# A change to a kernel

A Trainium2 kernel in raw Bass. Each change is traced through the code before it is run; then its result is given, and at the end why.

## The inputs

From the reference program:

~~~python
kernel_name = 'mk_xattn_ffn_d1_seqx_r8_f8f17d'
~~~

The reference program's inputs, by name, type and shape:

~~~text
x: float32 [2, 256, 256]
ctx_512: float32 [2, 512, 64]
L0_xattn_Wq: float32 [2048, 256]
L0_xattn_w_kc_q: float32 [16, 128, 192]
L0_xattn_w_kc_kv: float32 [16, 128, 64]
L0_xattn_W_qr: float32 [16, 192, 64]
L0_xattn_W_kr: float32 [16, 64, 64]
L0_xattn_Wo: float32 [256, 2048]
L0_ffn_gate_weight: float32 [32, 256]
L0_ffn_e_score_correction_bias: float32 [32]
L0_ffn_w1: float32 [32, 128, 256]
L0_ffn_w3: float32 [32, 128, 256]
L0_ffn_w2: float32 [32, 256, 128]
L0_ffn_ws1: float32 [128, 256]
L0_ffn_ws3: float32 [128, 256]
L0_ffn_ws2: float32 [256, 128]
~~~

## The kernel

This version passes the check below. Parts that the changes do not touch are left out, as marked.

~~~python
from contextlib import ExitStack
import numpy as np
import concourse.bass as bass
from concourse import mybir
ALU = mybir.AluOpType
ACT = mybir.ActivationFunctionType
AX = mybir.AxisListType
F32 = mybir.dt.float32
F32R = mybir.dt.float32r
U32 = mybir.dt.uint32
P = 128
B, S, D = 2, 256, 256
L, DC = 512, 64
H, K, R, CQ = 16, 128, 64, 192
T = B * S
TT = T // P
ND = D // P
LC = L // P
HALF = CQ // 2
E, G, GE, TOPG, TOPK, I = 32, 4, 8, 2, 4, 128
SCALE = 2.5
EPS = 1e-5
HG = 4
NG = H // HG
NCH = HG * HALF // P
NPG = HG // 2
NP = H // 2
COMBOS = ((0, 0), (1, 0), (1, 1), (2, 1))
NCO = len(COMBOS)
WM = HG * (D + CQ)
WG = NCO * 2 * P + NPG * P
WN = HG * (DC + D)
WGRP = WM + WG + WN
ORDER = ("M0", "M1", "M2", "G0", "G1", "M3", "A0", "B0", "A1", "B1", "N0", "N1",
         "A2", "B2", "R3", "P3")
USES = len(ORDER)
TILES = H * B * (S // P)
TPG = TILES // NG
WE = 2 * ND * I + D
NX = E + 1
RAW = 2 * WGRP // WE
SPL_M, SPL = 3, 5
AHEAD = 3
ROPE_V = 2
LOOK = 3
CB_PE = 2
CBR = 6
def build(nc, x, ctx_kv, w_attn, w_gate, gate_bias, w_exp, rope_q, rope_kv, ident_in, iota_in, c_dram, out):
    with ExitStack() as stack:
        def sb(name, shape, dt=F32):
            return stack.enter_context(nc.sbuf_tensor(name, shape, dt))
        def sem(name):
            return stack.enter_context(nc.semaphore(name))
        x_sb = sb("x_sb", [P, TT, D])
        xn = sb("xn", [P, TT, D])
        xnT = sb("xnT", [P, 2, ND, T], F32R)
        wring = sb("wring", [P, 2 * WGRP])
        msplit = sb("msplit", [P, SPL_M * 2 * WE], F32R)
        gmat = sb("gmat", [P, 2, NCO, P])
        nmat = sb("nmat", [P, NP, D])
        rope = sb("rope", [P, NCH, 4, S])
        abuf = sb("abuf", [P, 2, 2, T])
        rtmp = sb("rtmp", [P, 6, T])
        roped = sb("roped", [P, NCH, 2, T])
        qsp = sb("qsp", [P, 4, 2, T], F32R)
        kdup = sb("kdup", [P, 2, B * L], F32R)
        kvs = sb("kvs", [P, B * LC, P], F32R)
        prob = sb("prob", [P, 3, L])
        pT = sb("pT", [P, 2, 2, LC, S], F32R)
        ctmp = sb("ctmp", [P, 2, S])
        ctT = sb("ctT", [P, NP, T])
# ... lines 72 to 91 left out
        gidxf = sb("gidxf", [P, TT, 8])
        gmask = sb("gmask", [P, TT, G])
        masked = sb("masked", [P, TT, E])
        etop = sb("etop", [P, TT, 8])
        eidx = sb("eidx", [P, TT, 8], U32)
        eidxf = sb("eidxf", [P, TT, 8])
        emask = sb("emask", [P, TT, E])
        esel = sb("esel", [P, TT, E])
        wsum = sb("wsum", [P, TT, 3])
        comb = sb("comb", [P, TT, E])
        combT = prob[0:E, 2, :]
        epsc = sb("epsc", [P, 1])
        warm = sb("warm", [P, 2])
        bank = [stack.enter_context(nc.psum_tensor(f"bank{i}", [P, 512], F32)) for i in range(8)]
        work = bank[0:2]
        s_ps = bank[2:5]
        t_ps = bank[5:7]
        pv_ps = bank[7]
        h_ps = bank[0:4]
        r_ps = bank[3:5]
        cb_ps = bank[4]
        o_ps = bank[0:2]
        acc_ps = bank[5:7]
        g_ps = bank[7]
        def half_of(g):
            return (g % 2) * WGRP
        def wq(g, i, dc):
            a = half_of(g) + i * D + dc * P
            return wring[:, a:a + P]
        def wkcq(g, i):
            a = half_of(g) + HG * D + i * CQ
            return wring[:, a:a + CQ]
        def wqrT(g, m, ab):
            a = half_of(g) + WM + (m * 2 + ab) * P
            return wring[:, a:a + P]
        def wkrT(g, j):
            a = half_of(g) + WM + NCO * 2 * P + j * P
            return wring[:, a:a + P]
        def wkv(g, i):
            a = half_of(g) + WM + WG + i * DC
            return wring[:, a:a + DC]
        def woT(g, i):
            a = half_of(g) + WM + WG + HG * DC + i * D
            return wring[:, a:a + D]
        qsp_flat = qsp[:, :, :, :].rearrange("p a b t -> p (a b t)")
        m_v = msplit[:, 0:2 * ND * 2 * HG * HALF].rearrange("p (s d a n) -> p s d a n", s=2, d=ND, a=2)
        w_slots = [t.rearrange("p (s n) -> p s n", s=2) for t in
                   [msplit[:, r * 2 * WE:(r + 1) * 2 * WE] for r in range(SPL_M)] +
                   [qsp_flat[:, r * 2 * WE:(r + 1) * 2 * WE] for r in range(SPL - SPL_M)]]
        raw_v = wring[:, 0:RAW * WE].rearrange("p (r n) -> p r n", r=RAW)
        roped_flat = roped[:, :, :, :].rearrange("p c a t -> p (c a) t")
        pT_flat = pT[:, :, :, :, :].rearrange("p s b c q -> p (s b) (c q)")
        eq_v = prob[:, 0, :]
        probs = [prob[:, 0, :], prob[:, 1, :], prob[:, 2, :], xn[:, 0:2, :].rearrange("p t d -> p (t d)")]
        xT_f = abuf[:, :, :, 0:P]
        xn_out = [prob[:, 0, :], prob[:, 1, :]]
        def f(ap):
            return ap.bitcast(F32)
        d_x = sem("d_x"); d_kv = sem("d_kv"); d_const = sem("d_const"); d_rope = sem("d_rope"); d_gate = sem("d_gate")
        d_wm = [sem(f"d_wm{i}") for i in range(2)]
        d_wg = [sem(f"d_wg{i}") for i in range(2)]
        d_wn = [sem(f"d_wn{i}") for i in range(2)]
        d_raw = [sem(f"d_raw{i}") for i in range(RAW)]
        d_ct = sem("d_ct"); d_cb = [sem(f"d_cb{i}") for i in range(CBR)]
        d_out = sem("d_out")
        chain_v = sem("chain_v")
        chain_p = sem("chain_p")
        ln_std = sem("ln_std"); ln_mv = sem("ln_mv"); ln_xn = sem("ln_xn")
        kv_roped = sem("kv_roped"); kv_split = sem("kv_split")
        xT_mm = sem("xT_mm"); xT_hi = sem("xT_hi"); xT_lo = sem("xT_lo")
        kT_mm = sem("kT_mm"); kT_hi = sem("kT_hi"); kT_lo = sem("kT_lo")
        wk_full = sem("wk_full"); wk_out = sem("wk_out"); m_lo = sem("m_lo")
        rope_a = sem("rope_a"); rope_p = sem("rope_p")
        q_lo = sem("q_lo")
        s_mm = sem("s_mm"); s_max = sem("s_max"); s_exp = sem("s_exp"); s_inv = sem("s_inv"); s_norm = sem("s_norm")
        t_mm = sem("t_mm"); t_hi = sem("t_hi"); t_lo = sem("t_lo")
        pv_mm = sem("pv_mm"); c_half = sem("c_half"); c_sum = sem("c_sum")
        o_mm = sem("o_mm"); x1_done = sem("x1_done"); x1_stat = sem("x1_stat"); x2_std = sem("x2_std"); x2_mv = sem("x2_mv"); x2_n = sem("x2_n")
        y_mm = sem("y_mm"); y_f = sem("y_f"); y_hi = sem("y_hi"); y_lo = sem("y_lo")
        lg_mm = sem("lg_mm"); lg_sc = sem("lg_sc"); cmb = sem("cmb"); ct_mm = sem("ct_mm"); ct_sb = sem("ct_sb")
        cb_mm = sem("cb_mm"); cb_sb = sem("cb_sb"); wx_hi = sem("wx_hi"); wx_lo = sem("wx_lo")
        h1_mm = sem("h1_mm"); h3_mm = sem("h3_mm"); silu = sem("silu"); sw = sem("sw"); gated = sem("gated")
        g_hi = sem("g_hi"); g_lo = sem("g_lo"); w2_mm = sem("w2_mm"); fin = [sem(f"fin{i}") for i in range(ND)]
        STEADY = {0: "M0 M1", 1: "M2 G0", 2: "G1 M3", 3: "A0", 4: "B0", 5: "A1", 6: "B1", 7: "N0 N1", 8: "A2", 9: "B2",
                  10: "R0 R1", 11: "R2", 12: "R3", 13: "P0", 14: "P1", 15: "P2 P3"}
        PLAN = [
            {0: "-P0 -P1", 1: "-P2 -P3", 2: "M0 M1", 3: "M2 G0", 4: "G1 M3", 5: "A0", 6: "B0", 7: "A1", 8: "B1 N0 N1",
             9: "A2", 10: "B2", 11: "R0 R1", 12: "R2 R3", 13: "P0", 14: "P1 P2", 15: "P3"},
            STEADY,
            STEADY,
            {2: "O0", 4: "O1", 6: "O2", 8: "O3", 10: "O4", 11: "O5", 14: "O6"},
        ]
        def steps(t):
            g = t // TPG
            for s in PLAN[g].get(t % TPG, "").split():
                yield (g, s[1], int(s[2])) if s[0] == "-" else (g + 1, s[0], int(s[1]))
        PROLOGUE = [(0, s[0], int(s[1])) for s in "A0 B0 A1 B1 N0 N1 A2 B2 R0 R1 R2 R3".split()]
        def use(g, kind, i):
            return USES * g + ORDER.index(f"{kind}{i}")
        N_DONE = [use(g, "N", 1) + 1 for g in range(NG)]
        Q_DONE = [use(g, "B", 2) + 1 for g in range(NG)]
        block = stack.enter_context(nc.Block())
        def rope_half(eng, link, n, c, ab):
            own, other = abuf[:, n % 2, ab, :], abuf[:, n % 2, 1 - ab, :]
            cos = rope[:, c, 2 * ab, :].unsqueeze(1).to_broadcast([P, B, S])
            sin = rope[:, c, 2 * ab + 1, :].unsqueeze(1).to_broadcast([P, B, S])
            t0, t1 = rtmp[:, 2 * ab, :], rtmp[:, 2 * ab + 1, :]
            eng.tensor_tensor(t0.rearrange("p (b s) -> p b s", b=B), own.rearrange("p (b s) -> p b s", b=B), cos, ALU.mult)
            link(eng.tensor_tensor(t1.rearrange("p (b s) -> p b s", b=B), other.rearrange("p (b s) -> p b s", b=B), sin,
                                   ALU.mult))
            return eng.tensor_tensor(roped[:, c, ab, :], t0, t1, ALU.add)
        @block.sync
        def _(sp):
            sp.dma_start(x_sb[:, :, :], x).then_inc(d_x, 16)
            sp.dma_start(ident[:, :], ident_in).then_inc(d_const, 16)
            def load_group(g, part):
                a, n, s = {"m": (0, WM, d_wm), "g": (WM, WG, d_wg), "n": (WM + WG, WN, d_wn)}[part]
                sp.dma_start(wring[:, half_of(g) + a:half_of(g) + a + n], w_attn[g, :, a:a + n]).then_inc(s[g % 2], 16)
            load_group(0, "m")
            sp.dma_start(kv[:, :, :], ctx_kv).then_inc(d_kv, 16)
            sp.dma_start(kvtab[:, :, :, :], rope_kv).then_inc(d_kv, 16)
            sp.dma_start(rope[:, :, :, :], rope_q).then_inc(d_rope, 16)
            load_group(0, "g")
            load_group(0, "n")
            for part in "mgn":
                load_group(1, part)
            sp.dma_start(gateT[:, :, :], w_gate).then_inc(d_gate, 16)
            sp.dma_start(bias[:, :], gate_bias).then_inc(d_gate, 16)
            sp.dma_start(iota[:, :], iota_in).then_inc(d_gate, 16)
            for g in range(2, NG):
                sp.wait_ge(wk_full, N_DONE[g - 2])
                for part in "mgn":
                    load_group(g, part)
            def load_cb(e):
                if e < E:
                    sp.wait_ge(sw, e - CBR + 1)
                    sp.dma_start(roped_flat[:, e % CBR, :], c_dram[e:e + 1, :].to_broadcast([P, T])) \
                      .then_inc(d_cb[e % CBR], 16)
            for n in range(NX):
                if n < RAW:
                    last = NG - 2 if (n + 1) * WE <= WGRP else NG - 1
                    sp.wait_ge(wk_full, N_DONE[last])
                else:
                    sp.wait_ge(wx_lo, n - RAW + 1)
                sp.dma_start(raw_v[:, n % RAW, :], w_exp[n]).then_inc(d_raw[n % RAW], 16)
                if n == RAW - 1:
                    sp.wait_ge(ct_sb, 1)
                    sp.dma_start(c_dram, combT).then_inc(d_ct, 16)
                    sp.wait_ge(d_ct, 16)
                    for e in range(CB_PE, CBR):
                        sp.dma_start(roped_flat[:, e, :], c_dram[e:e + 1, :].to_broadcast([P, T])).then_inc(d_cb[e], 16)
                if n >= RAW:
                    load_cb(n - RAW + CBR)
            for e in range(NX - RAW + CBR, E):
                load_cb(e)
            for dc in range(ND):
                sp.wait_ge(fin[dc], 1)
                sp.dma_start(out[dc * P:(dc + 1) * P, :], xn_out[dc]).then_inc(d_out, 16)
            sp.wait_ge(d_out, 16 * ND)
        @block.tensor
        def _(pe):
            def split3(out_ap, a_hi, a_lo, b_hi, b_lo, first, last):
                pe.matmul(out_ap, a_hi, b_hi, start=first, stop=False)
                pe.matmul(out_ap, a_hi, b_lo, start=False, stop=False)
                return pe.matmul(out_ap, a_lo, b_hi, start=False, stop=last)
            def bank_free(u):
                if u >= 2:
                    g, k = divmod(u - 2, USES)
                    if ORDER[k][0] == "M":
                        pe.wait_ge(m_lo, HG * g + int(ORDER[k][1]) + 1)
                    elif ORDER[k][0] in "RP":
                        pe.wait_ge(q_lo, NPG * g + "RP".index(ORDER[k][0]) + 1)
                    else:
                        pe.wait_ge(wk_out, u - 1)
            def step(g, kind, i):
                if kind in "MGABN":
                    u = use(g, kind, i)
                    bank_free(u)
                if kind == "M":
                    pe.wait_ge(d_wm[g % 2], 16 * (g // 2 + 1))
                    for dc in range(ND):
                        mm = pe.matmul(work[u % 2][:, dc * CQ:(dc + 1) * CQ], wq(g, i, dc), wkcq(g, i),
                                       start=True, stop=True)
                    mm.then_inc(wk_full, 1)
                elif kind == "G":
                    pe.wait_ge(d_wg[g % 2], 16 * (g // 2 + 1))
                    for m, (_, j) in enumerate(COMBOS):
                        mm = pe.matmul(work[u % 2][:, m * P:(m + 1) * P], wqrT(g, m, i), wkrT(g, j),
                                       start=True, stop=True)
                    mm.then_inc(wk_full, 1)
                elif kind == "N":
                    pe.wait_ge(d_wn[g % 2], 16 * (g // 2 + 1))
                    for k in range(2):
                        mm = pe.matmul(work[u % 2][k * DC:(k + 1) * DC, 0:D], wkv(g, 2 * i + k), woT(g, 2 * i + k),
                                       start=True, stop=True)
                    mm.then_inc(wk_full, 1)
                elif kind in "AB":
                    ab = "AB".index(kind)
                    pe.wait_ge(m_lo, HG * g + i + 2)
                    if g == 0:
                        pe.wait_ge(xT_lo, ND)
                    for dc in range(ND):
                        cols = slice(i * P, (i + 1) * P)
                        mm = split3(work[u % 2][:, :], m_v[:, 0, dc, ab, cols], m_v[:, 1, dc, ab, cols],
                                    xnT[:, 0, dc, :], xnT[:, 1, dc, :], dc == 0, dc == ND - 1)
                    mm.then_inc(wk_full, 1)
                elif kind in "RP":
                    j = "RP".index(kind)
                    c, ab = j + i // 2, i % 2
                    u = use(g, kind, 3)
                    if i == 0:
                        bank_free(u)
                        pe.wait_ge(wk_out, use(g, "G", 1) + 1)
                    if ab == 0:
                        pe.wait_ge(rope_p, NCH * g + c + 1)
                        if g < ROPE_V:
                            pe.wait_ge(rope_a, NCH * g + c + 1)
                    mm = pe.matmul(work[u % 2][:, :], gmat[:, ab, COMBOS.index((c, j)), :], roped[:, c, ab, :],
                                   start=(i == 0), stop=(i == 3))
                    if i == 3:
                        mm.then_inc(wk_full, 1)
                else:
                    pe.wait_ge(wk_out, USES * NG)
                    pe.wait_ge(c_sum, 4 * i + 4)
                    for tt in range(TT):
                        mm = pe.matmul(o_ps[tt // 2][:, (tt % 2) * D:(tt % 2 + 1) * D], ctT[:, i, tt * P:(tt + 1) * P],
                                       nmat[:, i, :], start=(i == 0 and tt % 2 == 0), stop=(i == NP - 1 and tt % 2 == 1),
                                       skip_group_check=True)
                    if i == NP - 1:
                        mm.then_inc(o_mm, 1)
            def scores(t):
                h, b, st = t // 4, (t // 2) % 2, t % 2
                pe.wait_ge(q_lo, h // 2 + 1)
                if t == 0:
                    pe.wait_ge(kT_lo, 2)
                if t >= 3:
                    pe.wait_ge(s_exp, t - 2)
                q = qsp[:, (h // 2) % 4, h % 2, b * S + st * P:b * S + (st + 1) * P]
                pe.matmul(s_ps[t % 3][:, :], q, kdup[:, 0, b * L:(b + 1) * L], start=True, stop=False)
                pe.matmul(s_ps[t % 3][:, :], q, kdup[:, 1, b * L:(b + 1) * L], start=False, stop=True) \
                  .then_inc(s_mm, 1)
            def transposes(t):
                pe.wait_ge(s_norm, t + 1)
                if t >= 2:
                    pe.wait_ge(t_lo, t - 1)
                for lc in range(LC):
                    mm = pe.transpose(t_ps[t % 2][:, lc * P:(lc + 1) * P], probs[t % 4][:, lc * P:(lc + 1) * P],
                                      ident[:, :])
                mm.then_inc(t_mm, 1)
            def attend(hb):
                b = hb % 2
                pe.wait_ge(t_lo, 2 * hb + 2)
                if hb == 0:
                    pe.wait_ge(kv_split, 2)
                if hb >= 1:
                    pe.wait_ge(c_sum, hb)
                for n in range(2 * LC):
                    lc, hl = n // 2, n % 2
                    mm = pe.matmul(pv_ps[:, b * S:(b + 1) * S], kvs[:, b * LC + lc, :], pT[:, hl, hb % 2, lc, :],
                                   start=(n == 0), stop=(n == 2 * LC - 1))
                mm.then_inc(pv_mm, 1)
            pe.wait_ge(d_const, 16)
            for i in range(3):
                step(0, "M", i)
            for tt in range(TT):
                pe.wait_ge(ln_xn, tt + 1)
                for dc in range(ND):
                    mm = pe.transpose(t_ps[dc][:, tt * P:(tt + 1) * P], xn[:, tt, dc * P:(dc + 1) * P], ident[:, :])
            mm.then_inc(xT_mm, 1)
            for i in range(2):
                step(0, "G", i)
            step(0, "M", 3)
            step(*PROLOGUE[0])
            pe.wait_ge(kv_roped, 1)
            for n in range(B * LC):
                mm = pe.transpose(s_ps[n // LC][:, (n % LC) * P:(n % LC + 1) * P],
                                  kvr[:, n, :, :].rearrange("p a c -> p (a c)"), ident[:, :])
            mm.then_inc(kT_mm, 1)
            for s in PROLOGUE[1:]:
                step(*s)
            pe.wait_ge(kT_lo, 2)
            for t in range(LOOK):
                scores(t)
            for t in range(TILES):
                if t + LOOK < TILES:
                    scores(t + LOOK)
                for s in steps(t):
                    step(*s)
                transposes(t)
                if t % 2 == 1 and t >= 3:
                    attend((t - 3) // 2)
            attend(TILES // 2 - 1)
            step(NG, "O", NP - 1)
            def rows_T(tt):
                pe.wait_ge(x2_n, tt + 1)
                if tt >= 2:
                    pe.wait_ge(y_lo, tt - 1)
                for dc in range(ND):
                    mm = pe.transpose(r_ps[tt % 2][:, dc * P:(dc + 1) * P], xn[:, tt, dc * P:(dc + 1) * P], ident[:, :])
                mm.then_inc(y_mm, 1)
            def seed(tt):
                pe.wait_ge(x1_done, tt + 1)
                for dc in range(ND):
                    pe.matmul(acc_ps[dc][:, tt * P:(tt + 1) * P], x_sb[:, tt, dc * P:(dc + 1) * P], ident[:, :],
                              start=(tt == 0), stop=False, skip_group_check=True)
            def logits(tt):
                pe.wait_ge(y_f, tt + 1)
                for dc in range(ND):
                    mm = pe.matmul(g_ps[:, tt * E:(tt + 1) * E], xT_f[:, tt % 2, dc, :], gateT[:, dc, :],
                                   start=(dc == 0), stop=(dc == ND - 1))
                mm.then_inc(lg_mm, 1)
            def expert_in(n):
                if n >= 2:
                    pe.wait_ge(gated, n - 1)
                pe.wait_ge(wx_lo, n + 1)
                for w, signal in ((0, h1_mm), (1, h3_mm)):
                    for dc in range(ND):
                        a = (w * ND + dc) * I
                        mm = split3(h_ps[2 * (n % 2) + w][:, :], w_slots[n % SPL][:, 0, a:a + I], w_slots[n % SPL][:, 1, a:a + I],
                                    xnT[:, 0, dc, :], xnT[:, 1, dc, :], dc == 0, dc == ND - 1)
                    mm.then_inc(signal, 1)
            def expert_out(n):
                pe.wait_ge(g_lo, n + 1)
                for dc in range(ND):
                    a = 2 * ND * I + dc * P
                    w_hi, w_lo = w_slots[n % SPL][:, 0, a:a + P], w_slots[n % SPL][:, 1, a:a + P]
                    gh, gl = pT_flat[:, n % 2, 0:T], pT_flat[:, 2 + n % 2, 0:T]
                    for k, (wp, gp) in enumerate(((w_hi, gh), (w_hi, gl), (w_lo, gh))):
                        mm = pe.matmul(acc_ps[dc][:, :], wp, gp, start=False, stop=(n == NX - 1 and k == 2),
                                       skip_group_check=True)
                mm.then_inc(w2_mm, 1)
# ... lines 423 to 449 left out
        def _(act):
            act.wait_ge(ln_mv, TT)
            act.activation(std[:, 0:TT, 0], mv[:, 0:TT, 1], ACT.Sqrt, bias=epsc[:, :]).then_inc(ln_std, 1)
            act.activation(warm[:, 0:1], epsc[:, :], ACT.Exp)
            def step(g, kind, i):
                if kind in "MGABN":
                    u = use(g, kind, i)
                    act.wait_ge(wk_full, u + 1)
                if kind == "M":
                    if g >= 1:
                        act.wait_ge(wk_full, Q_DONE[g - 1])
                    act.copy(m_v[:, 0, :, :, i * HALF:(i + 1) * HALF],
                             work[u % 2][:, 0:ND * CQ].rearrange("p (d a n) -> p d a n", d=ND, a=2)).then_inc(wk_out, 1)
                elif kind == "G":
                    if g >= 1:
                        act.wait_ge(wk_full, use(g - 1, "P", 3) + 1)
                    act.copy(gmat[:, i, :, :].rearrange("p m n -> p (m n)"), work[u % 2][:, :]).then_inc(wk_out, 1)
                elif kind == "N":
                    act.copy(nmat[:, NPG * g + i, :], work[u % 2][:, 0:D]).then_inc(wk_out, 1)
                elif kind in "AB":
                    n = NCH * g + i
                    if n >= 2:
                        act.wait_ge(rope_p, n - 1)
                        if (n - 2) // NCH < ROPE_V:
                            act.wait_ge(rope_a, n - 1)
                    act.copy(abuf[:, n % 2, "AB".index(kind), :], work[u % 2][:, :]).then_inc(wk_out, 1)
                elif kind in "RP" and i == 3:
                    p = NPG * g + "RP".index(kind)
                    u = use(g, kind, 3)
                    act.wait_ge(wk_full, u + 1)
                    if p >= 4:
                        act.wait_ge(s_mm, 8 * (p - 3))
                    act.copy(qsp[0:R, p % 4, 0, :], work[u % 2][0:R, :])
                    act.copy(qsp[R:P, p % 4, 1, :], work[u % 2][R:P, :]).then_inc(wk_out, 1)
            def exps(t):
                act.wait_ge(s_max, t + 1)
                if t >= 4:
                    act.wait_ge(t_mm, t - 3)
                act.activation(probs[t % 4], s_ps[t % 3][:, :], ACT.Exp, bias=nmax[:, t:t + 1],
                               accum_out=psum_e[:, t:t + 1]).then_inc(s_exp, 1)
            def prob_hi(t):
                hb = t // 2
                act.wait_ge(t_mm, t + 1)
                if hb >= 2:
                    act.wait_ge(pv_mm, hb - 1)
                act.copy(pT[:, 0, hb % 2, :, (t % 2) * P:(t % 2 + 1) * P],
                         t_ps[t % 2][:, :].rearrange("p (c q) -> p c q", c=LC)).then_inc(t_hi, 1)
            def ctx_half(hb):
                h, b = divmod(hb, 2)
                act.wait_ge(pv_mm, hb + 1)
                if hb >= 2:
                    act.wait_ge(c_sum, hb - 1)
                dst, src = (0, DC) if h % 2 == 0 else (DC, 0)
                act.copy(ctmp[dst:dst + DC, hb % 2, :], pv_ps[src:src + DC, b * S:(b + 1) * S]).then_inc(c_half, 1)
            for i in range(3):
                step(0, "M", i)
            act.wait_ge(xT_mm, 1)
            for dc in range(ND):
                act.copy(xnT[:, 0, dc, :], t_ps[dc][:, :]).then_inc(xT_hi, 1)
            for i in range(2):
                step(0, "G", i)
            step(0, "M", 3)
            step(*PROLOGUE[0])
            act.wait_ge(kT_mm, 1)
            for n in range(2):
                act.copy(kdup[:, 0, n * L:(n + 1) * L], s_ps[n][:, :]).then_inc(kT_hi, 1)
            for s in PROLOGUE[1:]:
                step(*s)
            for t in range(LOOK):
                exps(t)
            for t in range(TILES):
                if t + LOOK < TILES:
                    exps(t + LOOK)
                for s in steps(t):
                    step(*s)
                prob_hi(t)
                if t % 2 == 0 and t >= 4:
                    ctx_half((t - 4) // 2)
            ctx_half(TILES // 2 - 2)
            ctx_half(TILES // 2 - 1)
            act.wait_ge(x2_mv, TT)
            act.activation(std[:, TT:2 * TT, 0], mv[:, TT:2 * TT, 1], ACT.Sqrt, bias=epsc[:, :]).then_inc(x2_std, 1)
            act.activation(warm[:, 1:2], epsc[:, :], ACT.Sigmoid)
            for tt in range(TT):
                act.wait_ge(y_mm, tt + 1)
                if tt >= 2:
                    act.wait_ge(lg_mm, tt - 1)
                ps = r_ps[tt % 2][:, 0:ND * P].rearrange("p (d q) -> p d q", d=ND)
                act.copy(xT_f[:, tt % 2, :, :], ps).then_inc(y_f, 1)
                act.copy(xnT[:, 0, :, tt * P:(tt + 1) * P], ps).then_inc(y_hi, 1)
            act.wait_ge(lg_mm, TT)
            act.activation(sc[:, :, :].rearrange("p t e -> p (t e)"), g_ps[:, 0:TT * E], ACT.Sigmoid).then_inc(lg_sc, 1)
            def silus(n):
                act.wait_ge(h1_mm, n + 1)
                if n >= 2:
                    act.wait_ge(sw, n - 2)
                    act.wait_ge(gated, n - 1)
                act.activation(rtmp[:, n % 2, :], h_ps[2 * (n % 2)][:, :], ACT.Silu).then_inc(silu, 1)
            def gate_hi(n):
                act.wait_ge(gated, n + 1)
                if n >= 2:
                    act.wait_ge(w2_mm, n - 1)
                act.copy(pT_flat[:, n % 2, 0:T], rtmp[:, 4 + n % 2, :]).then_inc(g_hi, 1)
# ... lines 553 to 567 left out
        def _(dve):
            links = [0]
            def link(ins):
                links[0] += 1
                ins.then_inc(chain_v, 1)
                dve.wait_ge(chain_v, links[0])
            def norm_rows(o, got, signal):
                dve.wait_ge(got, 1)
                link(dve.reciprocal(rstd[:, o:o + TT, 0], std[:, o:o + TT, 0]))
                for tt in range(TT):
                    dve.tensor_scalar(xn[:, tt, :], x_sb[:, tt, :], mv[:, o + tt, 0:1], rstd[:, o + tt, :],
                                      ALU.subtract, ALU.mult).then_inc(signal, 1)
# ... lines 580 to 587 left out
            norm_rows(0, ln_std, ln_xn)
            def step(g, kind, i):
                if kind == "M":
                    u = use(g, kind, i)
                    dve.wait_ge(wk_out, u + 1)
                    dve.tensor_tensor(m_v[:, 1, :, :, i * HALF:(i + 1) * HALF],
                                      work[u % 2][:, 0:ND * CQ].rearrange("p (d a n) -> p d a n", d=ND, a=2),
                                      f(m_v[:, 0, :, :, i * HALF:(i + 1) * HALF]), ALU.subtract).then_inc(m_lo, 1)
                elif kind == "B" and g < ROPE_V:
                    n = NCH * g + i
                    dve.wait_ge(wk_out, use(g, "B", i) + 1)
                    if g >= 1:
                        dve.wait_ge(wk_full, use(g - 1, "RPP"[i], 3) + 1)
                    rope_half(dve, link, n, i, 0).then_inc(rope_a, 1)
                    dve.wait_ge(rope_a, n + 1)
                elif kind in "RP" and i == 3:
                    p = NPG * g + "RP".index(kind)
                    u = use(g, kind, 3)
                    dve.wait_ge(wk_out, u + 1)
                    dve.tensor_tensor(qsp[R:P, p % 4, 0, :], work[u % 2][0:R, :], f(qsp[0:R, p % 4, 0, :]), ALU.subtract)
                    dve.tensor_tensor(qsp[0:R, p % 4, 1, :], work[u % 2][R:P, :], f(qsp[R:P, p % 4, 1, :]), ALU.subtract) \
                       .then_inc(q_lo, 1)
            def row_max(t):
                dve.wait_ge(s_mm, t + 1)
                dve.tensor_reduce(nmax[:, t:t + 1], s_ps[t % 3][:, :], AX.X, ALU.max, negate=True).then_inc(s_max, 1)
            def inverse(t):
                dve.wait_ge(s_exp, t + 1)
                dve.reciprocal(rsum[:, t:t + 1], psum_e[:, t:t + 1]).then_inc(s_inv, 1)
            def normalise(t):
                dve.wait_ge(s_inv, t + 1)
                dve.tensor_scalar(probs[t % 4], probs[t % 4], rsum[:, t:t + 1], None, ALU.mult).then_inc(s_norm, 1)
            def prob_lo(t):
                hb, q = t // 2, slice((t % 2) * P, (t % 2 + 1) * P)
                dve.wait_ge(t_hi, t + 1)
                dve.tensor_tensor(pT[:, 1, hb % 2, :, q], t_ps[t % 2][:, :].rearrange("p (c q) -> p c q", c=LC),
                                  f(pT[:, 0, hb % 2, :, q]), ALU.subtract).then_inc(t_lo, 1)
            def ctx_sum(hb):
                h, b = divmod(hb, 2)
                dve.wait_ge(c_half, hb + 1)
                r = (h % 2) * DC
                dve.tensor_tensor(ctT[r:r + DC, h // 2, b * S:(b + 1) * S], pv_ps[r:r + DC, b * S:(b + 1) * S],
                                  ctmp[r:r + DC, hb % 2, :], ALU.add).then_inc(c_sum, 1)
            for i in range(3):
                step(0, "M", i)
            for dc in range(ND):
                dve.wait_ge(xT_hi, dc + 1)
                dve.tensor_tensor(xnT[:, 1, dc, :], t_ps[dc][:, :], f(xnT[:, 0, dc, :]), ALU.subtract).then_inc(xT_lo, 1)
            step(0, "M", 3)
            dve.wait_ge(kv_roped, 1)
            dve.tensor_copy(kvs[:, :, 0:DC], kvr[:, :, 0, :]).then_inc(kv_split, 1)
            dve.wait_ge(kv_split, 1)
            dve.tensor_tensor(kvs[:, :, DC:P], kvr[:, :, 0, :], f(kvs[:, :, 0:DC]), ALU.subtract).then_inc(kv_split, 1)
            dve.wait_ge(d_rope, 16)
            step(*PROLOGUE[0])
            for n in range(2):
                dve.wait_ge(kT_hi, n + 1)
                dve.tensor_tensor(kdup[:, 1, n * L:(n + 1) * L], s_ps[n][:, :], f(kdup[:, 0, n * L:(n + 1) * L]),
                                  ALU.subtract).then_inc(kT_lo, 1)
            for s in PROLOGUE[1:]:
                step(*s)
            for t in range(LOOK):
                row_max(t)
            inverse(0)
            normalise(0)
            for t in range(TILES):
                if t + 1 < TILES:
                    inverse(t + 1)
                if t + LOOK < TILES:
                    row_max(t + LOOK)
                if t + 1 < TILES:
                    normalise(t + 1)
                if t >= 1:
                    prob_lo(t - 1)
                for s in steps(t):
                    step(*s)
                if t % 2 == 0 and t >= 4:
                    ctx_sum((t - 4) // 2)
            prob_lo(TILES - 1)
            ctx_sum(TILES // 2 - 2)
            ctx_sum(TILES // 2 - 1)
            def weight_hi(n):
                dve.wait_ge(d_raw[n % RAW], 16 * (n // RAW + 1))
                if n >= SPL:
                    dve.wait_ge(w2_mm, n - SPL + 1)
                dve.tensor_copy(w_slots[n % SPL][:, 0, :], raw_v[:, n % RAW, :]).then_inc(wx_hi, 1)
            for tt in range(TT):
# ... lines 674 to 734 left out
            def gate(n):
                dve.wait_ge(h3_mm, n + 1)
                if n >= 1:
                    dve.wait_ge(sw, n)
                else:
                    dve.wait_ge(silu, 1)
                s = rtmp[:, 2 + n % 2, :] if n >= 1 else rtmp[:, 0, :]
                if n >= 2:
                    dve.wait_ge(g_hi, n - 1)
                    dve.wait_ge(g_lo, n - 1)
                dve.tensor_tensor(rtmp[:, 4 + n % 2, :], h_ps[2 * (n % 2) + 1][:, :], s, ALU.mult).then_inc(gated, 1)
            def gate_lo(n):
                dve.wait_ge(g_hi, n + 1)
                dve.tensor_tensor(pT_flat[:, 2 + n % 2, 0:T], rtmp[:, 4 + n % 2, :], f(pT_flat[:, n % 2, 0:T]),
                                  ALU.subtract).then_inc(g_lo, 1)
# ... lines 750 to 760 left out
        def _(pool):
            links = [0]
            def link(ins):
                links[0] += 1
                ins.then_inc(chain_p, 1)
                pool.wait_ge(chain_p, links[0])
# ... lines 767 to 775 left out
            def ropes(g, c):
                n = NCH * g + c
                pool.wait_ge(wk_out, use(g, "B", c) + 1)
                if g >= 1:
                    pool.wait_ge(wk_full, use(g - 1, "RPP"[c], 3) + 1)
                if g >= ROPE_V:
                    if g == ROPE_V and c == 0:
                        pool.wait_ge(rope_a, NCH * ROPE_V)
                    link(rope_half(pool, link, n, c, 0))
                rope_half(pool, link, n, c, 1).then_inc(rope_p, 1)
                pool.wait_ge(rope_p, n + 1)
            def weight_lo(n):
                if n < SPL_M:
                    pool.wait_ge(d_raw[n], 16)
                    if n == 0:
                        pool.wait_ge(wk_full, Q_DONE[NG - 1])
                    link(pool.tensor_copy(w_slots[n][:, 0, :], raw_v[:, n, :]))
                else:
                    pool.wait_ge(wx_hi, n - SPL_M + 1)
                pool.tensor_tensor(w_slots[n % SPL][:, 1, :], raw_v[:, n % RAW, :], f(w_slots[n % SPL][:, 0, :]),
                                   ALU.subtract).then_inc(wx_lo, 1)
            def weigh(n):
                pool.wait_ge(silu, n + 1)
                e = n - 1
                if e < CB_PE:
                    pool.wait_ge(cb_sb, e + 1)
                else:
                    pool.wait_ge(d_cb[e % CBR], 16 * (e // CBR + (e % CBR >= CB_PE)))
                if n >= 3:
                    pool.wait_ge(gated, n - 1)
                pool.tensor_tensor(rtmp[:, 2 + n % 2, :], rtmp[:, n % 2, :], roped_flat[:, e % CBR, :], ALU.mult) \
                    .then_inc(sw, 1)
            pool.wait_ge(d_rope, 16)
            for g in range(NG):
                for c in range(NCH):
                    ropes(g, c)
            for n in range(SPL_M + 1):
                weight_lo(n)
            for n in range(1, NX):
                weigh(n)
                if n + AHEAD < NX:
                    weight_lo(n + AHEAD)
def rope_tables(length, dim):
    inv = (np.float32(1.0) / np.float32(10000.0) ** (np.arange(0, dim, 2, dtype=np.float32) / np.float32(dim)))
    f = np.arange(length, dtype=np.float32)[:, None] * inv.astype(np.float32)[None, :]
    return np.repeat(np.sin(f), 2, axis=-1), np.repeat(np.cos(f), 2, axis=-1)
def kernel(x, ctx_512, L0_xattn_Wq, L0_xattn_w_kc_q, L0_xattn_w_kc_kv, L0_xattn_W_qr, L0_xattn_W_kr, L0_xattn_Wo,
           L0_ffn_gate_weight, L0_ffn_e_score_correction_bias, L0_ffn_w1, L0_ffn_w3, L0_ffn_w2, L0_ffn_ws1,
           L0_ffn_ws3, L0_ffn_ws2):
    import concourse.bacc as bacc
    from concourse.bass_utils import run_bass_kernel_spmd
    a = np.asarray
    c = np.ascontiguousarray
    f32 = np.float32
    x_l = c(a(x).reshape(TT, P, D).transpose(1, 0, 2))
    kv_l = c(a(ctx_512).reshape(B * LC, P, DC).transpose(1, 0, 2))
    w_attn = np.zeros((NG, P, WGRP), f32)
    wq = a(L0_xattn_Wq).reshape(NG, HG, K, D)
    w_attn[:, :, 0:HG * D] = wq.transpose(0, 2, 1, 3).reshape(NG, K, HG * D)
    w_attn[:, :, HG * D:WM] = a(L0_xattn_w_kc_q).reshape(NG, HG, K, CQ).transpose(0, 2, 1, 3).reshape(NG, K, HG * CQ)
    wqr, wkr = a(L0_xattn_W_qr), a(L0_xattn_W_kr)
    for g in range(NG):
        for m, (ch, j) in enumerate(COMBOS):
            for i in range(2):
                head = 2 * j + i
                lo, hi = max(ch * P, head * HALF), min((ch + 1) * P, (head + 1) * HALF)
                if lo >= hi:
                    continue
                for ab in range(2):
                    col = WM + (m * 2 + ab) * P + lo - ch * P
                    q0 = ab * HALF + lo - head * HALF
                    w_attn[g, i * R:(i + 1) * R, col:col + hi - lo] = wqr[g * HG + head, q0:q0 + hi - lo, :].T
        for j in range(NPG):
            for i in range(2):
                col = WM + NCO * 2 * P + j * P + i * DC
                w_attn[g, i * R:(i + 1) * R, col:col + DC] = wkr[g * HG + 2 * j + i].T
    o = WM + WG
    w_attn[:, :, o:o + HG * DC] = a(L0_xattn_w_kc_kv).reshape(NG, HG, K, DC).transpose(0, 2, 1, 3).reshape(NG, K, HG * DC)
    w_attn[:, :, o + HG * DC:] = a(L0_xattn_Wo).T.reshape(NG, HG, K, D).transpose(0, 2, 1, 3).reshape(NG, K, HG * D)
    gate_l = c(a(L0_ffn_gate_weight).T.reshape(ND, P, E).transpose(1, 0, 2))
    bias_l = c(np.broadcast_to(a(L0_ffn_e_score_correction_bias), (P, E)))
    w1 = np.concatenate([a(L0_ffn_ws1)[None], a(L0_ffn_w1)])
    w3 = np.concatenate([a(L0_ffn_ws3)[None], a(L0_ffn_w3)])
    w2 = np.concatenate([a(L0_ffn_ws2)[None], a(L0_ffn_w2)])
    w_exp = np.concatenate([w.transpose(0, 2, 1).reshape(NX, ND, P, I).transpose(0, 2, 1, 3).reshape(NX, P, ND * I)
                            for w in (w1, w3)] + [w2.transpose(0, 2, 1)], axis=2)
    sin_q, cos_q = rope_tables(S, CQ)
    rope_q = np.zeros((P, NCH, 4, S), f32)
    for ch in range(NCH):
        i = (ch * P + np.arange(P)) % HALF
        rope_q[:, ch, 0], rope_q[:, ch, 1] = cos_q.T[i], -sin_q.T[i]
        rope_q[:, ch, 2], rope_q[:, ch, 3] = cos_q.T[i + HALF], sin_q.T[i + HALF]
    sin_k, cos_k = rope_tables(L, DC)
    sign = np.where(np.arange(DC) < DC // 2, f32(-1), f32(1))
    rope_kv = c(np.stack([cos_k, sin_k * sign], 1).reshape(LC, P, 2, DC).transpose(1, 0, 2, 3).astype(f32))
    ident = np.eye(P, dtype=f32)
    iota = c(np.broadcast_to(np.arange(E, dtype=f32), (P, E)))
    nc = bacc.Bacc("TRN2", target_bir_lowering=False, num_devices=1)
    arrays = {"x": x_l, "ctx_kv": kv_l, "w_attn": w_attn, "w_gate": gate_l, "gate_bias": bias_l, "w_exp": c(w_exp),
              "rope_q": rope_q, "rope_kv": rope_kv, "ident": ident, "iota": iota}
    aps = [nc.dram_tensor(f"in_{n}", v.shape, mybir.dt.from_np(v.dtype), kind="ExternalInput").ap()
           for n, v in arrays.items()]
    c_dram = nc.dram_tensor("combine_scratch", (E, T), F32, kind="Internal").ap()
    out = nc.dram_tensor("out_T", (D, T), F32, kind="ExternalOutput").ap()
    build(nc, *aps, c_dram, out)
    r = run_bass_kernel_spmd(nc, [{f"in_{n}": v for n, v in arrays.items()}], core_ids=[0])
    return r.results[0]["out_T"].T.reshape(B, S, D)
~~~

## The check

Each version is built for the chip and then run in the instruction-level simulator with its race detector on. The run must end, and the outputs must be finite and agree with the reference within bounds. A version can fail by a data race, a semaphore race, a deadlock, NaN or inf, wrong values, a read of memory that it has not written, or a refusal by the build. The simulator fills memory that was never written with NaN and refuses most reads of bytes that still belong to an earlier tile.

## Change 1, to the kernel above

~~~diff
--- before.py
+++ after.py
@@ -31,8 +31,7 @@
 WG = NCO * 2 * P + NPG * P
 WN = HG * (DC + D)
 WGRP = WM + WG + WN
-ORDER = ("M0", "M1", "M2", "G0", "G1", "M3", "A0", "B0", "A1", "B1", "N0", "N1",
-         "A2", "B2", "R3", "P3")
+ORDER = ("M0", "M1", "A0", "B0", "M2", "G0", "A1", "B1", "G1", "N0", "R3", "M3", "N1", "A2", "B2", "P3")
 USES = len(ORDER)
 TILES = H * B * (S // P)
 TPG = TILES // NG
@@ -41,7 +40,7 @@
 RAW = 2 * WGRP // WE
 SPL_M, SPL = 3, 5
 AHEAD = 3
-ROPE_V = 2
+ROPE_V = 1
 LOOK = 3
 CB_PE = 2
 CBR = 6
@@ -116,10 +115,10 @@
         def half_of(g):
             return (g % 2) * WGRP
         def wq(g, i, dc):
-            a = half_of(g) + i * D + dc * P
+            a = half_of(g) + i * (D + CQ) + dc * P
             return wring[:, a:a + P]
         def wkcq(g, i):
-            a = half_of(g) + HG * D + i * CQ
+            a = half_of(g) + i * (D + CQ) + D
             return wring[:, a:a + CQ]
         def wqrT(g, m, ab):
             a = half_of(g) + WM + (m * 2 + ab) * P
@@ -148,7 +147,7 @@
         def f(ap):
             return ap.bitcast(F32)
         d_x = sem("d_x"); d_kv = sem("d_kv"); d_const = sem("d_const"); d_rope = sem("d_rope"); d_gate = sem("d_gate")
-        d_wm = [sem(f"d_wm{i}") for i in range(2)]
+        d_wm = [[sem(f"d_wm{i}_{j}") for j in range(2)] for i in range(2)]
         d_wg = [sem(f"d_wg{i}") for i in range(2)]
         d_wn = [sem(f"d_wn{i}") for i in range(2)]
         d_raw = [sem(f"d_raw{i}") for i in range(RAW)]
@@ -172,20 +171,20 @@
         cb_mm = sem("cb_mm"); cb_sb = sem("cb_sb"); wx_hi = sem("wx_hi"); wx_lo = sem("wx_lo")
         h1_mm = sem("h1_mm"); h3_mm = sem("h3_mm"); silu = sem("silu"); sw = sem("sw"); gated = sem("gated")
         g_hi = sem("g_hi"); g_lo = sem("g_lo"); w2_mm = sem("w2_mm"); fin = [sem(f"fin{i}") for i in range(ND)]
-        STEADY = {0: "M0 M1", 1: "M2 G0", 2: "G1 M3", 3: "A0", 4: "B0", 5: "A1", 6: "B1", 7: "N0 N1", 8: "A2", 9: "B2",
-                  10: "R0 R1", 11: "R2", 12: "R3", 13: "P0", 14: "P1", 15: "P2 P3"}
+        LATE = {0: "-P0", 1: "-P1", 2: "-P2 -P3"}
+        EARLY = {3: "M0 M1", 4: "A0", 5: "B0", 6: "M2 G0", 7: "A1", 8: "B1", 9: "G1", 10: "N0",
+                 11: "R0 R1", 12: "R2 R3", 13: "M3 N1", 14: "A2", 15: "B2"}
         PLAN = [
-            {0: "-P0 -P1", 1: "-P2 -P3", 2: "M0 M1", 3: "M2 G0", 4: "G1 M3", 5: "A0", 6: "B0", 7: "A1", 8: "B1 N0 N1",
-             9: "A2", 10: "B2", 11: "R0 R1", 12: "R2 R3", 13: "P0", 14: "P1 P2", 15: "P3"},
-            STEADY,
-            STEADY,
-            {2: "O0", 4: "O1", 6: "O2", 8: "O3", 10: "O4", 11: "O5", 14: "O6"},
+            {**EARLY, 0: "-B2", 1: "-P0 -P1", 2: "-P2", 3: "-P3 M0", 4: "M1 A0"},
+            {**LATE, **EARLY},
+            {**LATE, **EARLY},
+            {**LATE, 4: "O0", 5: "O1", 6: "O2", 8: "O3", 10: "O4", 11: "O5", 14: "O6"},
         ]
         def steps(t):
             g = t // TPG
             for s in PLAN[g].get(t % TPG, "").split():
                 yield (g, s[1], int(s[2])) if s[0] == "-" else (g + 1, s[0], int(s[1]))
-        PROLOGUE = [(0, s[0], int(s[1])) for s in "A0 B0 A1 B1 N0 N1 A2 B2 R0 R1 R2 R3".split()]
+        PROLOGUE = [(0, s[0], int(s[1])) for s in "M0 M1 A0 B0 M2 G0 A1 B1 G1 N0 R0 R1 R2 R3 M3 N1 A2".split()]
         def use(g, kind, i):
             return USES * g + ORDER.index(f"{kind}{i}")
         N_DONE = [use(g, "N", 1) + 1 for g in range(NG)]
@@ -205,22 +204,24 @@
             sp.dma_start(x_sb[:, :, :], x).then_inc(d_x, 16)
             sp.dma_start(ident[:, :], ident_in).then_inc(d_const, 16)
             def load_group(g, part):
-                a, n, s = {"m": (0, WM, d_wm), "g": (WM, WG, d_wg), "n": (WM + WG, WN, d_wn)}[part]
-                sp.dma_start(wring[:, half_of(g) + a:half_of(g) + a + n], w_attn[g, :, a:a + n]).then_inc(s[g % 2], 16)
-            load_group(0, "m")
+                a, n, s = {"m0": (0, WM // 2, d_wm[g % 2][0]), "m1": (WM // 2, WM // 2, d_wm[g % 2][1]),
+                           "g": (WM, WG, d_wg[g % 2]), "n": (WM + WG, WN, d_wn[g % 2])}[part]
+                sp.dma_start(wring[:, half_of(g) + a:half_of(g) + a + n], w_attn[g, :, a:a + n]).then_inc(s, 16)
+            load_group(0, "m0")
+            load_group(0, "m1")
             sp.dma_start(kv[:, :, :], ctx_kv).then_inc(d_kv, 16)
             sp.dma_start(kvtab[:, :, :, :], rope_kv).then_inc(d_kv, 16)
             sp.dma_start(rope[:, :, :, :], rope_q).then_inc(d_rope, 16)
             load_group(0, "g")
             load_group(0, "n")
-            for part in "mgn":
+            for part in ("m0", "m1", "g", "n"):
                 load_group(1, part)
             sp.dma_start(gateT[:, :, :], w_gate).then_inc(d_gate, 16)
             sp.dma_start(bias[:, :], gate_bias).then_inc(d_gate, 16)
             sp.dma_start(iota[:, :], iota_in).then_inc(d_gate, 16)
             for g in range(2, NG):
                 sp.wait_ge(wk_full, N_DONE[g - 2])
-                for part in "mgn":
+                for part in ("m0", "m1", "g", "n"):
                     load_group(g, part)
             def load_cb(e):
                 if e < E:
@@ -268,7 +269,7 @@
                     u = use(g, kind, i)
                     bank_free(u)
                 if kind == "M":
-                    pe.wait_ge(d_wm[g % 2], 16 * (g // 2 + 1))
+                    pe.wait_ge(d_wm[g % 2][i // 2], 16 * (g // 2 + 1))
                     for dc in range(ND):
                         mm = pe.matmul(work[u % 2][:, dc * CQ:(dc + 1) * CQ], wq(g, i, dc), wkcq(g, i),
                                        start=True, stop=True)
@@ -351,23 +352,20 @@
                                    start=(n == 0), stop=(n == 2 * LC - 1))
                 mm.then_inc(pv_mm, 1)
             pe.wait_ge(d_const, 16)
-            for i in range(3):
-                step(0, "M", i)
+            for s in PROLOGUE[0:2]:
+                step(*s)
             for tt in range(TT):
                 pe.wait_ge(ln_xn, tt + 1)
                 for dc in range(ND):
                     mm = pe.transpose(t_ps[dc][:, tt * P:(tt + 1) * P], xn[:, tt, dc * P:(dc + 1) * P], ident[:, :])
             mm.then_inc(xT_mm, 1)
-            for i in range(2):
-                step(0, "G", i)
-            step(0, "M", 3)
-            step(*PROLOGUE[0])
+            step(*PROLOGUE[2])
             pe.wait_ge(kv_roped, 1)
             for n in range(B * LC):
                 mm = pe.transpose(s_ps[n // LC][:, (n % LC) * P:(n % LC + 1) * P],
                                   kvr[:, n, :, :].rearrange("p a c -> p (a c)"), ident[:, :])
             mm.then_inc(kT_mm, 1)
-            for s in PROLOGUE[1:]:
+            for s in PROLOGUE[3:]:
                 step(*s)
             pe.wait_ge(kT_lo, 2)
             for t in range(LOOK):
@@ -501,19 +499,16 @@
                     act.wait_ge(c_sum, hb - 1)
                 dst, src = (0, DC) if h % 2 == 0 else (DC, 0)
                 act.copy(ctmp[dst:dst + DC, hb % 2, :], pv_ps[src:src + DC, b * S:(b + 1) * S]).then_inc(c_half, 1)
-            for i in range(3):
-                step(0, "M", i)
+            for s in PROLOGUE[0:2]:
+                step(*s)
             act.wait_ge(xT_mm, 1)
             for dc in range(ND):
                 act.copy(xnT[:, 0, dc, :], t_ps[dc][:, :]).then_inc(xT_hi, 1)
-            for i in range(2):
-                step(0, "G", i)
-            step(0, "M", 3)
-            step(*PROLOGUE[0])
+            step(*PROLOGUE[2])
             act.wait_ge(kT_mm, 1)
             for n in range(2):
                 act.copy(kdup[:, 0, n * L:(n + 1) * L], s_ps[n][:, :]).then_inc(kT_hi, 1)
-            for s in PROLOGUE[1:]:
+            for s in PROLOGUE[3:]:
                 step(*s)
             for t in range(LOOK):
                 exps(t)
@@ -627,23 +622,22 @@
                 r = (h % 2) * DC
                 dve.tensor_tensor(ctT[r:r + DC, h // 2, b * S:(b + 1) * S], pv_ps[r:r + DC, b * S:(b + 1) * S],
                                   ctmp[r:r + DC, hb % 2, :], ALU.add).then_inc(c_sum, 1)
-            for i in range(3):
-                step(0, "M", i)
+            for s in PROLOGUE[0:2]:
+                step(*s)
             for dc in range(ND):
                 dve.wait_ge(xT_hi, dc + 1)
                 dve.tensor_tensor(xnT[:, 1, dc, :], t_ps[dc][:, :], f(xnT[:, 0, dc, :]), ALU.subtract).then_inc(xT_lo, 1)
-            step(0, "M", 3)
             dve.wait_ge(kv_roped, 1)
             dve.tensor_copy(kvs[:, :, 0:DC], kvr[:, :, 0, :]).then_inc(kv_split, 1)
             dve.wait_ge(kv_split, 1)
             dve.tensor_tensor(kvs[:, :, DC:P], kvr[:, :, 0, :], f(kvs[:, :, 0:DC]), ALU.subtract).then_inc(kv_split, 1)
             dve.wait_ge(d_rope, 16)
-            step(*PROLOGUE[0])
+            step(*PROLOGUE[2])
             for n in range(2):
                 dve.wait_ge(kT_hi, n + 1)
                 dve.tensor_tensor(kdup[:, 1, n * L:(n + 1) * L], s_ps[n][:, :], f(kdup[:, 0, n * L:(n + 1) * L]),
                                   ALU.subtract).then_inc(kT_lo, 1)
-            for s in PROLOGUE[1:]:
+            for s in PROLOGUE[3:]:
                 step(*s)
             for t in range(LOOK):
                 row_max(t)
@@ -831,8 +825,8 @@
     kv_l = c(a(ctx_512).reshape(B * LC, P, DC).transpose(1, 0, 2))
     w_attn = np.zeros((NG, P, WGRP), f32)
     wq = a(L0_xattn_Wq).reshape(NG, HG, K, D)
-    w_attn[:, :, 0:HG * D] = wq.transpose(0, 2, 1, 3).reshape(NG, K, HG * D)
-    w_attn[:, :, HG * D:WM] = a(L0_xattn_w_kc_q).reshape(NG, HG, K, CQ).transpose(0, 2, 1, 3).reshape(NG, K, HG * CQ)
+    wkcq = a(L0_xattn_w_kc_q).reshape(NG, HG, K, CQ)
+    w_attn[:, :, 0:WM] = np.concatenate([wq, wkcq], axis=3).transpose(0, 2, 1, 3).reshape(NG, K, WM)
     wqr, wkr = a(L0_xattn_W_qr), a(L0_xattn_W_kr)
     for g in range(NG):
         for m, (ch, j) in enumerate(COMBOS):
~~~

### Trace

1. Hunks in order.
 - `ORDER` is permuted: M0=0, M1=1, A0=2, B0=3, M2=4, G0=5, A1=6, B1=7, G1=8, N0=9, R3=10, M3=11, N1=12, A2=13, B2=14, P3=15. This moves some `work` bank parities and most `wk_full`/`wk_out` thresholds.
 - `ROPE_V` goes from 2 to 1, shifting rope work from Vector to Pool (`rtmp`, `roped`, `rope_a`, `rope_p`).
 - `wq`/`wkcq` use per-head offsets in `wring`.
 - `d_wm` becomes 2x2 semaphores.
 - `PLAN` and `PROLOGUE` are new.
 - `load_group` has parts m0 and m1; the M step waits on `d_wm[g % 2][i // 2]`.
 - The PE, ACT and DVE prologues follow `PROLOGUE`.
 - The host packs Wq and w_kc_q per head.

2. Does the issue order equal `ORDER`, so that the counts mean what `use` says? The prologue runs M0 M1 A0 B0 M2 G0 A1 B1 G1 N0 R0..R3 M3 N1 A2, then t=0 B2, t=1 P0 P1, t=2 P2, t=3 P3 M0, t=4 M1 A0, t=5 B0, t=6 M2 G0. That is uses 0..15, then 16 onward. `{**EARLY, 0: ..., 3: "-P3 M0", 4: "M1 A0"}` overrides EARLY's keys 3 and 4, so nothing is duplicated. A middle group: t=19 M0 M1, 20 A0, ..., 29 M3 N1, 30 A2, 31 B2, then 32 P0, 33 P1, 34 P2 P3, 35 M0 M1. "-P0" at t=32 yields g=2, which is the group whose B2 was issued at t=31. The last group has LATE at t=48..50, then O0 at 52. Counts agree, ending at 64.

3. Bank reuse, from `bank_free(u)`, which looks at u-2.
 - A0 (2) waits `m_lo` 1; B0 (3) waits `m_lo` 2; M2 (4) waits `wk_out` 3; G0 (5) waits 4.
 - A1 (6) waits `m_lo` 3; B1 (7) `wk_out` 6; G1 (8) 7; N0 (9) 8; R (10) 9; M3 (11) 10.
 - N1 (12) follows R3, so `q_lo` 1; A2 (13) waits `m_lo` 4; B2 (14) `wk_out` 13; P (15) 14.
 - M0 of the next group (16) waits `wk_out` 15; M1 (17) waits `q_lo` 2.
 Each names the last reader of that bank. R0..R3 (bank 0) and P0..P3 (bank 1) have no other work step between them, so each accumulation group stays whole.

4. Does A0 read M data that is not ready, now that M2 and M3 come later? Chunk i covers columns 128i to 128i+127 with 96 per head: chunk 0 needs heads 0 and 1, chunk 1 heads 1 and 2, chunk 2 heads 2 and 3. `pe.wait_ge(m_lo, HG * g + i + 2)` demands 2, 3, 4. The reverse hazard: M2 writes columns 192..287 while A0/B0 read 0..127, and M3 writes 288..383 while A1/B1 read 128..255. These are disjoint. Across groups, ACT waits `wk_full >= Q_DONE[g - 1]` (15 for g=1), past B2, and DVE writes only after ACT. Order holds.

5. Weight ring. WM=1792, half 896 = 2*448, so m0 is heads 0 and 1, matching `i // 2`. The host concatenates D=256 and CQ=192 per head, transposes to (NG, K, HG, 448) and reshapes; the device offset `i * (D + CQ)`, then `+ D`, matches. Is N1 still the last reader of a half? M3 is 11, G1 is 8, N0 is 9 and N1 is 12, so `N_DONE[0]`=13 still follows them all; the Trainium skill's TensorE page states that matmuls complete in program order. SP reloads group 2 at 13 and group 3 at 29. The raw expert loads wait 45 or 61, also after all M, G and N of that half. Each `d_wm` semaphore has one DMA in flight, since its second load follows consumption of the first.

6. Gmat and R. R0 waits `wk_out` through G1 (9), so both halves exist. R needs rope chunks 0 and 1 only (`c = j + i // 2`), issued before it; P needs chunks 1 and 2 and follows B2. For gmat overwrites, ACT G of group g waits P3 of g-1.

7. `ROPE_V = 1`. For g=0 DVE does ab=0 and Pool ab=1. At g=1, c=0 Pool waits `rope_a` 3, all of DVE's chunks, before it takes `rtmp[0:2]` and `roped[:, 0, 0]`. PE's g>=1 waits use `rope_p` alone, which Pool raises after the ab=0 half. ACT's abuf reuse: n=2 waits `rope_p`/`rope_a` 1; n=3 waits 2/2; n=4 waits 3/3; n=5 waits `rope_p` 4 only, since (5-2)//3=1. Roped reuse: chunk 0 waits R3 of g-1, chunks 1 and 2 P3 of g-1, both issued before the new A/B steps. Covered.

8. Prologue deadlock? PE: M0, M1, transposes, then A0 waits `xT_lo` 2. ACT: M0, M1, `xT_hi`. DVE: M0, M1, `xT_lo`, with `norm_rows` earlier. ACT A0 then waits `kT_mm`, which PE gives after A0 and `kv_roped`. DVE gives `kT_lo` after `kT_hi`, then B0's rope, M2, B1, R3, M3. PE's R2 needs `rope_a` 2, from B1, which DVE reaches before its R3 wait. N1 waits `q_lo` 1 after R3. No cycle. The `kv_roped` producer is left out, and these hunks do not alter it.

9. Steady deadlock? scores(8) at t=5 needs `q_lo` 2: P3 at t=3. scores(16) at t=13 needs 3: R3 at t=12, issued by PE before its transposes and served by ACT and DVE in their t=12 steps. scores(56) at t=53 needs 8: P3 at t=50. DVE's g=0 B2 is in its t=0 steps and PE's P2 is at t=2. The qsp slot reuse for p=4 at t=28 waits `s_mm` 8, long met. All advance.

10. O0 now comes two tiles after P3 of group 3. P3 is use 63, bank 1, read by ACT and then by DVE for `q_lo`. O0 waits only `wk_out` 64 and `c_sum` 4, neither covering DVE's read. Is it ordered otherwise? At t=51 `transposes` needs `s_norm` 52, raised by DVE in loop 50 before its steps, so that does not help; scores(55) needs `q_lo` 7 only. But `attend(24)` at t=51 waits `c_sum` 24, and `ctx_sum(23)` runs in DVE's t=50 iteration after `for s in steps(t)`. VectorE is strict FIFO, as the Trainium skill's PSUM page says, so `q_lo` 8's read is finished before that increment. O0 at t=52 follows attend(24) on PE. Closed by `pe.wait_ge(c_sum, hb)`.

11. O thresholds: O5 at t=59 needs `c_sum` 24, available from t=50; O6 at t=62 needs 28, from ctx_sum(27) at t=58. The msplit weight slots wait `Q_DONE[3]`=63, past the last A/B. Two extra semaphores are a small growth, and no SBUF shape changes.

12. Weighing: no printed line shows a fault. The riskiest new access is O0's write to bank 1 against DVE's last `q_lo` read; it is closed through attend(24)'s `c_sum` wait. The forecast is that the version passes, with residual risk in a missed transitive ordering.

Verdict before the run: it passes the check (chance of passing: 88 in 100).

### Result

The version passed the check.

## Why change 1 passed

A near version deadlocked:

~~~text
DeadlockException: Deadlock detected!
simulate(): machine quiescent with 17 timeline(s) still parked — deadlock:
  core 0 I-2456: parked on SemWait { wait: SyncWait { sync_type: semaphore, id: 152, ant_name: Some("s_max"), wait_mode: sem_ge_imm, wait_value: Some(7), wait_reg: None }, receive_overhead_ns: 4 }
  core 0 I-3400: parked on SemWait { wait: SyncWait { sync_type: semaphore, id: 146, ant_name: Some("wk_out"), wait_mode: sem_ge_imm, wait_value: Some(17), wait_reg: None }, receive_overhead_ns: 7 }
[cut]
~~~

From that version to this one:

~~~diff
--- before.py
+++ after.py
@@ -176,5 +176,5 @@
                  11: "R0 R1", 12: "R2 R3", 13: "M3 N1", 14: "A2", 15: "B2"}
         PLAN = [
-            {**EARLY, 0: "-B2", 1: "-P0 -P1", 2: "M0", 3: "-P2 -P3 M1"},
+            {**EARLY, 0: "-B2", 1: "-P0 -P1", 2: "-P2", 3: "-P3 M0", 4: "M1 A0"},
             {**LATE, **EARLY},
             {**LATE, **EARLY},
~~~

The rule is in the code: step waits are absolute counts from `use`, so the steps that increment `wk_full` and `wk_out` must be issued exactly in `ORDER`. The easiest place to break this is the late end of group 0, where P3 is use 15 and M0 of group 1 is use 16. The line `3: "-P3 M0"` keeps them in that order.

The near version put `2: "M0"` before `3: "-P2 -P3 M1"`. Traced by hand, ACT's M0 waits for `wk_full` 17. PE's M0 makes 16 and the later P3 makes 17, so ACT copies M0 and raises `wk_out` only to 16. Vector's M0 at t=2 waits for `wk_out` 17, which ACT would raise with its P3 copy at t=3. ACT first runs `exps(t + LOOK)`, and `exps(6)` waits for `s_max` 7. That comes from Vector's `row_max(6)` at t=3, behind the blocked M0.

The message prints exactly these two waits, `s_max` 7 and `wk_out` 17; that they belong to ACT and Vector is likely, since it names no engine. In the passing plan Vector issues `row_max(6)` before its t=3 steps, and both engines take P3 and then M0.

On a chip. No chip run of this version is shown, and a pass in the simulator leaves that open.

The trace in hindsight. The forecast was right. Step 2 decided it: it ran the issue order against `ORDER` and placed P3 at t=3 directly before M0, the property the near version lost. Steps 3 and 9 recount correctly: M0 (16) waits `wk_out` 15, M1 (17) waits `q_lo` 2, and P3 at t=3 precedes `scores(8)` at t=5. Step 10's chain also holds: `attend(24)` waits for `c_sum` 24, raised by `ctx_sum(23)` at t=50. Step 8 left the `kv_roped` producer open as unprinted; the pass settles that doubt for the simulator.

To carry over. When a plan that feeds several engines is reordered and its waits use absolute positions in a list, run the plan across each group boundary and check that the counted steps leave in exactly the list's order.
